# A change to a kernel

A Trainium2 kernel in raw Bass. Each change is traced through the code before it is run; then its result is given, and at the end why.

## The inputs

The reference program's inputs, by name, type and shape:

~~~text
x: float32 [8, 256, 128]
ctx_768: float32 [8, 256, 96]
L0_xattn_Wq: float32 [128, 128]
L0_xattn_Wk: float32 [128, 96]
L0_xattn_Wv: float32 [128, 96]
L0_xattn_Wo: float32 [128, 128]
L0_ffn_gate_w: float32 [128, 8]
L0_ffn_gate_b: float32 [8]
L0_ffn_sw1: float32 [1, 128, 256]
L0_ffn_sb1: float32 [1, 256]
L0_ffn_sw2: float32 [1, 128, 128]
L0_ffn_sb2: float32 [1, 128]
L0_ffn_rw1: float32 [8, 128, 256]
L0_ffn_rb1: float32 [8, 256]
L0_ffn_rw2: float32 [8, 128, 128]
L0_ffn_rb2: float32 [8, 128]
~~~

## The kernel

This version passes the check below. Parts that the changes do not touch are left out, as marked.

~~~python
from contextlib import ExitStack
import concourse.bass as bass
from concourse import mybir
F32 = mybir.dt.float32
F32R = mybir.dt.float32r
ALU = mybir.AluOpType
ACT = mybir.ActivationFunctionType
X = mybir.AxisListType.X
P = 128
EPS = 1e-5
def xattn_moe_kernel(nc, x, ctx, wq, wk, wv, wo, gate_w, gate_b, sw1, sb1, sw2, sb2, rw1, rb1, rw2, rb2, out):
    B, S, D = x.shape
    DC = ctx.shape[2]
    E = rw1.shape[0]
    NX = E + 1
    FF = rw2.shape[1]
    IB = S // P
    CB = 2
    TC = CB * IB
    N = TC * P
    C = B // CB
    assert D == P and FF == P and N == 512 and NX % 3 == 0
    with ExitStack() as stack:
        def sb(name, shape, dt=F32):
            return stack.enter_context(nc.sbuf_tensor(name, shape, dt))
        def sem(name):
            return stack.enter_context(nc.semaphore(name))
        bank = [stack.enter_context(nc.psum_tensor(f"bank{i}", [P, 512], F32)) for i in range(8)]
        x_sb = sb("x_sb", [P, B * IB, D])
        ctx_sb = sb("ctx_sb", [P, B * IB, DC])
# ... lines 31 to 33 left out
        b1_rows = sb("b1_rows", [NX, 2 * FF])
# ... lines 35 to 37 left out
        gate_b_col = sb("gate_b_col", [P, 1])
        ident = sb("ident", [P, P])
        mean_of_partitions = sb("mean_of_partitions", [P, P])
# ... lines 41 to 45 left out
        qk_w = sb("qk_w", [P, DC])
        vo_w = sb("vo_w", [DC, D])
        b1_cols = sb("b1_cols", [P, 2, NX])
# ... lines 49 to 56 left out
        xn = sb("xn", [P, 2, TC, D])
        xn_t = sb("xn_t", [P, N])
        ctx_t = sb("ctx_t", [DC, N])
        t_sb = sb("t_sb", [DC, N])
        v_sb = sb("v_sb", [P, C, TC, D])
# ... lines 62 to 64 left out
        sim_mv = sb("sim_mv", [P, CB, 2])
        sim_avg = sb("sim_avg", [P, CB, 2])
# ... lines 67 to 69 left out
        prob = sb("prob", [P, CB, IB, S])
        row_sum = sb("row_sum", [P, CB, IB])
        row_inv = sb("row_inv", [P, CB, IB])
        prob_t = sb("prob_t", [P, CB, IB, S])
        x1 = sb("x1", [P, B * IB, D])
        logits_t = sb("logits_t", [E, N])
        logits = sb("logits", [P, TC, E])
# ... lines 77 to 84 left out
        cw_parts = sb("cw_parts", [P, TC, 2, E])
        x2_head = sb("x2_head", [P, C, N], F32R)
        x2_rest = sb("x2_rest", [P, C, N], F32R)
        cw_t = sb("cw_t", [P, C, N], F32R)
# ... lines 89 to 95 left out
        attn_w_in, ffn_w_in, small_in, stored = sem("attn_w_in"), sem("ffn_w_in"), sem("small_in"), sem("stored")
        ident_ready, consts_ready, pool_order = sem("ident_ready"), sem("consts_ready"), sem("pool_order")
        w_heads, w_rests = sem("w_heads"), sem("w_rests")
        setup_ps, setup_sb = sem("setup_ps"), sem("setup_sb")
        dve_order = sem("dve_order")
        ln_var, ln_r, xn_ready = [sem("ln1_var"), sem("ln2_var")], [sem("ln1_r"), sem("ln2_r")], [sem("xn1_ready"), sem("xn2_ready")]
        xnt_ps, xnt_sb, ctxt_ps, ctxt_sb = sem("xnt_ps"), sem("xnt_sb"), sem("ctxt_ps"), sem("ctxt_sb")
        t_ps, t_ready, v_ps, v_ready = sem("t_ps"), sem("t_ready"), sem("v_ps"), sem("v_ready")
        sim_ps, simstat_sb, simavg_ps, simavg_sb = sem("sim_ps"), sem("simstat_sb"), sem("simavg_ps"), sem("simavg_sb")
        simvar_sb, simr_sb, negmax_sb = sem("simvar_sb"), sem("simr_sb"), sem("negmax_sb")
        prob_sb, probt_ps, probt_sb, attn_ps, x1_ready = sem("prob_sb"), sem("probt_ps"), sem("probt_sb"), sem("attn_ps"), sem("x1_ready")
        x2t_ps, x2_head_sb, x2_rest_sb = sem("x2t_ps"), sem("x2_head_sb"), sem("x2_rest_sb")
        lgt_ps, lgt_sb, lg_ps, lg_sb = sem("lgt_ps"), sem("lgt_sb"), sem("lg_ps"), sem("lg_sb")
        gz_sb, gexp_sb, cw_sb, cwt_ps, cwt_sb = sem("gz_sb"), sem("gexp_sb"), sem("cw_sb"), sem("cwt_ps"), sem("cwt_sb")
# ... lines 110 to 116 left out
            return slice(TC * c, TC * (c + 1))
        def per_token(v, shape):
            return v.unsqueeze(2).broadcast_to(shape)
        HID, CW_B, OUT_B, BU, BV, BW = bank[0:3], bank[3], bank[4], bank[5], bank[6], bank[7]
        GROUPS = [(0, 1), (1, 3), (3, 6), (6, NX)]
        ORDER_OF_SPLITS = 2
        def splits_for(e):
            return ORDER_OF_SPLITS + 2 * (1 + next(g for g, (lo, hi) in enumerate(GROUPS) if lo <= e < hi))
# ... lines 125 to 165 left out
        def _(pool):
            order = [0]
            def wait_own(ins):
                order[0] += 1
                ins.then_inc(pool_order, 1)
                pool.wait_ge(pool_order, order[0])
            def rstd(which, c):
                pool.wait_ge(ln_var[which], c + 1)
                if c >= 1:
                    pool.wait_ge(xn_ready[which], c)
                pool.tensor_tensor(ln_rstd[:, which, :], ln_veps[:, which, :], minus_half[:, 0:TC], ALU.pow).then_inc(ln_r[which], 1)
            def scores_rstd(c):
                pool.wait_ge(simvar_sb, c + 1)
                if c >= 1:
                    pool.wait_ge(prob_sb, CB * c)
                pool.tensor_tensor(sim_r[:, :], sim_veps[:, :], minus_half[:, 0:CB], ALU.pow).then_inc(simr_sb, 1)
            def split_rests(lo, hi):
                for k, (head, rest, whole) in enumerate(split_list()):
                    if lo <= k < hi:
                        pool.wait_ge(w_heads, k + 1)
                        pool.tensor_tensor(rest, whole, head.bitcast(F32), ALU.subtract).then_inc(w_rests, 1)
# ... lines 187 to 206 left out
                wait_own(pool.affine_select(out=pick_f[:, :, :], in_=pick_f[:, :, :], compare_op=ALU.not_equal, fill=1.0,
                                            base=base, pattern=[[-1, E], [0, P]], channel_multiplier=1))
            scores_rstd(0)
            split_rests(0, 4)
            rstd(1, 0)
            pool.tensor_copy(pick[:, :, :], pick_f[:, :, :]).then_inc(consts_ready, 1)
            split_rests(4, 8)
            for c in range(C):
                for e in range(NX):
                    if e == 0 and c == 0:
                        split_rests(8, 10)
                    if e == 2 and c + 1 < C:
                        scores_rstd(c + 1)
                    if e == 5 and c + 2 < C:
                        rstd(0, c + 2)
                    if e == 6 and c + 1 < C:
                        rstd(1, c + 1)
                    expert_rest(c, e)
        @block.scalar
        def _(scalar):
            copy = scalar.copy
            def xn_copy(c):
                scalar.wait_ge(xnt_ps, c + 1)
                if c >= 1:
                    scalar.wait_ge(t_ps, c)
                copy(xn_t[:, :], BU[:, :]).then_inc(xnt_sb, 1)
            def ctx_copy(c):
                scalar.wait_ge(ctxt_ps, c + 1)
                if c >= 1:
                    scalar.wait_ge(sim_ps, CB * c)
                copy(ctx_t[:, :], BV[0:DC, :]).then_inc(ctxt_sb, 1)
            def t_copy(c):
                scalar.wait_ge(t_ps, c + 1)
                if c >= 1:
                    scalar.wait_ge(sim_ps, CB * c)
                copy(t_sb[:, :], BU[0:DC, :]).then_inc(t_ready, 1)
            def v_copy(c):
                scalar.wait_ge(v_ps, c + 1)
                copy(v_sb[:, c].rearrange("p t d -> p (t d)"), BV[:, :]).then_inc(v_ready, 1)
            def exponentials(c):
                scalar.wait_ge(negmax_sb, c + 1)
                if c >= 1:
                    scalar.wait_ge(probt_ps, CB * c)
                    scalar.wait_ge(x1_ready, c)
                for j in range(CB):
                    for i in range(IB):
                        last = scalar.activation(prob[:, j, i, :], (BW, BU)[j][:, i * S:(i + 1) * S], ACT.Exp,
                                                 bias=neg_max[:, j, i:i + 1], scale=sim_r[:, j:j + 1],
                                                 accum_out=row_sum[:, j, i:i + 1])
                    last.then_inc(prob_sb, 1)
            def prob_copy(m):
                j = m % CB
                scalar.wait_ge(probt_ps, m + 1)
                if m >= CB:
                    scalar.wait_ge(attn_ps, m // CB)
                copy(prob_t[:, j].rearrange("p k q -> p (k q)"), (BV, BW)[j][:, :]).then_inc(probt_sb, 1)
            def x2_heads(c):
                scalar.wait_ge(x2t_ps, c + 1)
                copy(x2_head[:, c, :], BW[:, :]).then_inc(x2_head_sb, 1)
            def logits_bias(c):
                scalar.wait_ge(lgt_ps, c + 1)
                if c >= 1:
                    scalar.wait_ge(lg_ps, c)
                scalar.activation(logits_t[:, :], BW[0:E, :], ACT.Identity, bias=gate_b_col[0:E, :]).then_inc(lgt_sb, 1)
            def logits_copy(c):
                scalar.wait_ge(lg_ps, c + 1)
                if c >= 1:
                    scalar.wait_ge(gz_sb, c)
                copy(logits[:, :, :].rearrange("p t e -> p (t e)"), BW[:, 0:TC * E]).then_inc(lg_sb, 1)
            def router_exp(c):
                scalar.wait_ge(gz_sb, c + 1)
                if c >= 1:
                    scalar.wait_ge(cw_sb, c)
                scalar.activation(g_exp[:, :, :], g_z[:, :, :], ACT.Exp).then_inc(gexp_sb, 1)
            def cw_copy(c):
                scalar.wait_ge(cwt_ps, c + 1)
                if c == 0:
                    scalar.wait_ge(consts_ready, 2 + E)
                copy(cw_t[0:2 * E, c, :], BV[0:2 * E, :]).then_inc(cwt_sb, 1)
            def split_heads(lo, hi):
                for k, (head, _, whole) in enumerate(split_list()):
                    if lo <= k < hi:
                        copy(head, whole).then_inc(w_heads, 1)
            def expert_silu(c, e):
                n, k = NX * c + e, e % 3
# ... lines 292 to 295 left out
            def expert_head(n):
                k = n % 3
                scalar.wait_ge(act_sb, n + 1)
                if n >= 3:
                    scalar.wait_ge(y_ps, n - 2)
                copy(act_head[:, k, :], act[:, k, :]).then_inc(head_sb, 1)
# ... lines 302 to 315 left out
            t_copy(0)
            scalar.wait_ge(small_in, 16 * 7)
            scalar.wait_ge(setup_ps, 4)
            copy(b1_cols[:, :, :].rearrange("p h e -> p (h e)"), bank[3][:, 0:2 * NX]).then_inc(setup_sb, 1)
            split_heads(0, 2)
            scalar.wait_ge(ffn_w_in, 64)
            split_heads(2, 6)
            exponentials(0)
            prob_copy(0)
            prob_copy(1)
            split_heads(6, 10)
            xn_copy(1)
            ctx_copy(1)
            x2_heads(0)
            t_copy(1)
            v_copy(1)
            logits_bias(0)
            logits_copy(0)
            router_exp(0)
            for c in range(C):
                for e in range(NX):
                    nxt, nxt2 = c + 1 < C, c + 2 < C
                    if e == 2 and c >= 1:
                        out_bias(c - 1)
                    expert_silu(c, e)
                    if NX * c + e >= 1:
                        expert_head(NX * c + e - 1)
                    if e == 0:
                        cw_copy(c)
                    if e == 3 and nxt:
                        exponentials(c + 1)
                    if e == 4 and nxt:
                        prob_copy(CB * (c + 1))
                        prob_copy(CB * (c + 1) + 1)
                    if e == 7:
                        if nxt2:
                            xn_copy(c + 2)
                            ctx_copy(c + 2)
                        if nxt:
                            x2_heads(c + 1)
                    if e == 8:
                        if nxt2:
                            t_copy(c + 2)
                            v_copy(c + 2)
                        if nxt:
                            logits_bias(c + 1)
                            logits_copy(c + 1)
                            router_exp(c + 1)
            expert_head(NX * C - 1)
            out_bias(C - 1)
        @block.vector
        def _(dve):
            order = [0]
            def own(ins):
                order[0] += 1
                return ins.then_inc(dve_order, 1)
            def wait_own():
                dve.wait_ge(dve_order, order[0])
            def ln_statistics(which, c, src):
                for i in range(TC):
                    own(dve.bn_stats(ln_stats[:, which, i, :], src[:, TC * c + i, :]))
                wait_own()
                for i in range(TC):
                    own(dve.bn_aggr(ln_mv[:, which, i, :], ln_stats[:, which, i, :]))
                wait_own()
                if c >= 1:
                    dve.wait_ge(ln_r[which], c)
                dve.tensor_scalar(ln_veps[:, which, :], ln_mv[:, which, :, 1], EPS, None, ALU.add).then_inc(ln_var[which], 1)
            def ln_normalise(which, c, src, transposed):
                dve.wait_ge(ln_r[which], c + 1)
                if c >= 1:
                    dve.wait_ge(transposed, c)
                for i in range(TC):
                    last = dve.tensor_scalar(xn[:, which, i, :], src[:, TC * c + i, :], ln_mv[:, which, i, 0:1],
                                             ln_rstd[:, which, i:i + 1], ALU.subtract, ALU.mult)
                last.then_inc(xn_ready[which], 1)
            def scores_statistics(m):
                j = m % CB
                scores = (BW, BU)[j]
                dve.wait_ge(sim_ps, m + 1)
                own(dve.tensor_reduce(row_max[:, j, :], scores[:, :].rearrange("p (i k) -> p i k", i=IB), X, ALU.max))
                own(dve.bn_stats(sim_stats[:, j, :], scores[:, :]))
                wait_own()
                own(dve.bn_aggr(sim_mv[:, j, :], sim_stats[:, j, :]))
            def scores_squares(c):
                wait_own()
                own(dve.tensor_tensor(sim_sq[:, :], sim_mv[:, :, 0], sim_mv[:, :, 0], ALU.mult))
                wait_own()
                dve.tensor_tensor(sim_mv[:, :, 1], sim_sq[:, :], sim_mv[:, :, 1], ALU.add).then_inc(simstat_sb, 1)
            def scores_variance(c):
                dve.wait_ge(simavg_ps, c + 1)
                dve.tensor_copy(sim_avg[:, :, :].rearrange("p j k -> p (j k)"), BV[:, 0:2 * CB]).then_inc(simavg_sb, 1)
                dve.wait_ge(simavg_sb, c + 1)
                own(dve.tensor_tensor(sim_sq[:, :], sim_avg[:, :, 0], sim_avg[:, :, 0], ALU.mult))
                wait_own()
                dve.scalar_tensor_tensor(sim_veps[:, :], sim_avg[:, :, 1], EPS, sim_sq[:, :],
                                         ALU.add, ALU.subtract).then_inc(simvar_sb, 1)
            def scores_scale(c):
                dve.wait_ge(simr_sb, c + 1)
                for j in range(CB):
                    last = dve.tensor_scalar(neg_max[:, j, :], row_max[:, j, :], sim_r[:, j:j + 1], -1.0, ALU.mult, ALU.mult)
                last.then_inc(negmax_sb, 1)
            def residual(c):
                dve.wait_ge(prob_sb, CB * (c + 1))
                own(dve.reciprocal(row_inv[:, :, :], row_sum[:, :, :]))
                wait_own()
                dve.wait_ge(attn_ps, c + 1)
                for i in range(TC):
                    last = dve.scalar_tensor_tensor(x1[:, TC * c + i, :], BU[:, i * D:(i + 1) * D],
                                                    row_inv[:, i // IB, i % IB:i % IB + 1], x_sb[:, TC * c + i, :],
                                                    ALU.mult, ALU.add)
                last.then_inc(x1_ready, 1)
            def second_statistics(c):
                dve.wait_ge(x1_ready, c + 1)
                ln_statistics(1, c, x1)
            def x2_rests(c):
                dve.wait_ge(x2_head_sb, c + 1)
                dve.tensor_tensor(x2_rest[:, c, :], BW[:, :], x2_head[:, c, :].bitcast(F32), ALU.subtract).then_inc(x2_rest_sb, 1)
            full = [P, TC, E]
            def router_logits(c):
                dve.wait_ge(lg_sb, c + 1)
                own(dve.tensor_reduce(g_max[:, :], logits[:, :, :], X, ALU.max))
                wait_own()
                if c >= 1:
                    dve.wait_ge(gexp_sb, c)
                dve.tensor_tensor(g_z[:, :, :], logits[:, :, :], per_token(g_max[:, :], full), ALU.subtract).then_inc(gz_sb, 1)
# ... lines 442 to 486 left out
            def final(c):
                dve.wait_ge(tok_ps, c + 1)
                rows = x1[:, tiles(c), :].rearrange("p t d -> p (t d)")
                dve.tensor_tensor(rows, CW_B[:, :], rows, ALU.add).then_inc(final_sb, 1)
# ... lines 491 to 498 left out
            scores_scale(0)
            dve.wait_ge(consts_ready, 1 + E)
            residual(0)
            second_statistics(0)
            ln_normalise(1, 0, x1, x2t_ps)
            x2_rests(0)
            router_logits(0)
            router_weights(0)
            dve.wait_ge(setup_sb, 4)
            for c in range(C):
                for e in range(NX):
                    nxt, nxt2 = c + 1 < C, c + 2 < C
                    if e == 3 and c >= 1:
                        final(c - 1)
                    if e == 2 and nxt:
                        scores_variance(c + 1)
                    expert_gate(c, e)
                    if e == 0 and nxt:
                        scores_statistics(CB * (c + 1))
                    if e == 1 and nxt:
                        scores_statistics(CB * (c + 1) + 1)
                        scores_squares(c + 1)
                    if e == 2 and nxt:
                        scores_scale(c + 1)
                    if e == 4 and nxt2:
                        dve.wait_ge(x_in[c + 2], 16)
                        ln_statistics(0, c + 2, x_sb)
                    if e == 5 and nxt2:
                        ln_normalise(0, c + 2, x_sb, xnt_ps)
                    if e == 5 and nxt:
                        residual(c + 1)
                        second_statistics(c + 1)
                    if e == 6 and nxt:
                        ln_normalise(1, c + 1, x1, x2t_ps)
                    if e == 7 and nxt:
                        x2_rests(c + 1)
                    if e == 8 and nxt:
                        router_logits(c + 1)
                        router_weights(c + 1)
            final(C - 1)
        @block.tensor
        def _(pe):
            def mm(dst, lhs, rhs, start=True, stop=True):
                return pe.matmul(dst, lhs, rhs, start=start, stop=stop, skip_group_check=True)
            def transpose_x(c):
                pe.wait_ge(xn_ready[0], c + 1)
                if c >= 1:
                    pe.wait_ge(x1_ready, c)
                for i in range(TC):
                    last = pe.transpose(BU[:, i * P:(i + 1) * P], xn[:, 0, i, :], ident[:, :])
                last.then_inc(xnt_ps, 1)
            def transpose_ctx(c):
                pe.wait_ge(ctx_in[c], 16)
                if c >= 1:
                    pe.wait_ge(probt_sb, CB * c - 1)
                for i in range(TC):
                    last = pe.transpose(BV[0:DC, i * P:(i + 1) * P], ctx_sb[:, TC * c + i, :], ident[:, :])
                last.then_inc(ctxt_ps, 1)
            def project_q(c):
                pe.wait_ge(xnt_sb, c + 1)
                mm(BU[0:DC, :], qk_w[:, :], xn_t[:, :]).then_inc(t_ps, 1)
            def project_v(c):
                pe.wait_ge(ctxt_sb, c + 1)
                for i in range(TC):
                    last = mm(BV[:, i * D:(i + 1) * D], ctx_t[:, i * P:(i + 1) * P], vo_w[:, :])
                last.then_inc(v_ps, 1)
            def scores(c):
                pe.wait_ge(t_ready, c + 1)
                pe.wait_ge(ctxt_sb, c + 1)
                if c >= 1:
                    pe.wait_ge(lg_sb, c)
                for j in range(CB):
                    for i in range(IB):
                        q = (IB * j + i) * P
                        last = mm((BW, BU)[j][:, i * S:(i + 1) * S], t_sb[:, q:q + P], ctx_t[:, j * S:(j + 1) * S])
                    last.then_inc(sim_ps, 1)
            def scores_average(c):
                pe.wait_ge(simstat_sb, c + 1)
                if c == 0:
                    pe.wait_ge(consts_ready, 1)
                    pe.wait_ge(v_ready, 1)
                else:
                    pe.wait_ge(cwt_sb, c)
                mm(BV[:, 0:2 * CB], mean_of_partitions[:, :], sim_mv[:, :, :].rearrange("p j k -> p (j k)")).then_inc(simavg_ps, 1)
            def transpose_prob(c):
                pe.wait_ge(prob_sb, CB * (c + 1))
                for j in range(CB):
                    for k in range(IB):
                        for i in range(IB):
                            last = pe.transpose((BV, BW)[j][:, k * S + i * P:k * S + (i + 1) * P],
                                                prob[:, j, i, k * P:(k + 1) * P], ident[:, :])
                    last.then_inc(probt_ps, 1)
            def attend(c):
                pe.wait_ge(v_ready, c + 1)
                for j in range(CB):
                    pe.wait_ge(probt_sb, CB * c + j + 1)
                    for i in range(IB):
                        for k in range(IB):
                            last = mm(BU[:, (IB * j + i) * D:(IB * j + i + 1) * D], prob_t[:, j, k, i * P:(i + 1) * P],
                                      v_sb[:, c, IB * j + k, :], start=k == 0, stop=k == IB - 1)
                last.then_inc(attn_ps, 1)
            def transpose_x2(c):
                pe.wait_ge(xn_ready[1], c + 1)
                pe.wait_ge(probt_sb, CB * (c + 1))
                for i in range(TC):
                    last = pe.transpose(BW[:, i * P:(i + 1) * P], xn[:, 1, i, :], ident[:, :])
                last.then_inc(x2t_ps, 1)
            def router(c):
                pe.wait_ge(x2_head_sb, c + 1)
                pe.wait_ge(x2_rest_sb, c + 1)
                if c == 0:
                    pe.wait_ge(w_rests, 1)
                parts = [(g, xs) for g in (gate_head, gate_rest) for xs in (x2_head, x2_rest)]
                for k, (g, xs) in enumerate(parts):
                    last = mm(BW[:, :], g[:, :], xs[:, c, :], start=k == 0, stop=k == 3)
                last.then_inc(lgt_ps, 1)
            def transpose_logits(c):
                pe.wait_ge(lgt_sb, c + 1)
                for i in range(TC):
                    last = pe.transpose(BW[:, i * E:(i + 1) * E], logits_t[:, i * P:(i + 1) * P], ident[0:E, 0:E])
                last.then_inc(lg_ps, 1)
            def transpose_cw(c):
                pe.wait_ge(cw_sb, c + 1)
                pe.wait_ge(v_ready, min(c + 2, C))
                for i in range(TC):
                    last = pe.transpose(BV[0:2 * E, i * P:(i + 1) * P], cw_parts[:, i].rearrange("p h e -> p (h e)"), ident[:, :])
                last.then_inc(cwt_ps, 1)
            def hidden(c, e, half):
                n = NX * c + e
# ... lines 628 to 634 left out
                mm(dst[:, :], w1_head[:, e, cols], x2_rest[:, c, :], False, False)
                mm(dst[:, :], w1_rest[:, e, cols], x2_head[:, c, :], False, True).then_inc((a_ps, b_ps)[half], 1)
            def spread_cw(c, e):
                if E * c + e > 1:
                    pe.wait_ge(scaled_sb, E * c + e - 1)
                if e == 1:
                    pe.wait_ge(cwt_sb, c + 1)
                if e == 3 and c >= 1:
                    pe.wait_ge(final_sb, c)
                mm(CW_B[:, :], pick[:, e - 1, :], cw_t[:, c, :]).then_inc(cw_ps, 1)
            def down(n):
# ... lines 646 to 648 left out
                if e == 0 and c >= 1:
                    pe.wait_ge(outt_sb, c)
                if e == 1:
                    mm(OUT_B[:, :], b2_head[:, :], cw_t[:, c, :], False, False)
                    mm(OUT_B[:, :], b2_rest[:, :], cw_t[:, c, :], False, False)
                mm(OUT_B[:, :], w2_head[:, e, :], act_head[:, k, :], e == 0, False)
                mm(OUT_B[:, :], w2_head[:, e, :], act_rest[:, k, :], False, False)
                mm(OUT_B[:, :], w2_rest[:, e, :], act_head[:, k, :], False, e == NX - 1).then_inc(y_ps, 1)
            def to_tokens(c, cw_used):
                pe.wait_ge(outt_sb, c + 1)
                pe.wait_ge(scaled_sb, cw_used)
                for i in range(TC):
                    last = pe.transpose(CW_B[:, i * P:(i + 1) * P], out_t[:, i * P:(i + 1) * P], ident[:, :])
                last.then_inc(tok_ps, 1)
# ... lines 663 to 671 left out
            project_v(0)
            project_q(0)
            scores(0)
            pe.wait_ge(small_in, 16 * 7)
            for h in range(2):
                last = pe.transpose(bank[3][:, h * NX:(h + 1) * NX], b1_rows[:, h * FF:(h + 1) * FF], ident[0:NX, 0:NX])
            last.then_inc(setup_ps, 1)
            scores_average(0)
            transpose_prob(0)
            attend(0)
            transpose_x(1)
            transpose_ctx(1)
            transpose_x2(0)
            project_q(1)
            project_v(1)
            router(0)
            transpose_logits(0)
            pe.wait_ge(setup_sb, 4)
            for c in range(C):
                for e in range(NX):
                    n = NX * c + e
# ... lines 693 to 696 left out
                    if e == 3 and c >= 1:
                        to_tokens(c - 1, E * c + e - 1)
                    hidden(c, e, 1)
                    if e == 0 and nxt:
                        scores(c + 1)
                    if e == 1:
                        if c == 0:
                            pe.wait_ge(consts_ready, 3 + E)
                    if e == 4 and nxt:
                        transpose_prob(c + 1)
                    if e == 7:
                        if nxt2:
                            transpose_x(c + 2)
                            transpose_ctx(c + 2)
                        if nxt:
                            transpose_x2(c + 1)
                    if e == 8:
                        if nxt2:
                            project_q(c + 2)
                            project_v(c + 2)
                        if nxt:
                            router(c + 1)
                    if e == 0:
                        transpose_cw(c)
                    if 1 <= e and e != 3:
                        spread_cw(c, e)
                    if e == 1 and nxt:
                        scores_average(c + 1)
                    if n >= 2:
                        down(n - 2)
                    if e == 3:
                        spread_cw(c, e)
                    if e == 5 and nxt:
                        attend(c + 1)
                    if e == 8 and nxt:
                        transpose_logits(c + 1)
            down(NX * C - 2)
            down(NX * C - 1)
            to_tokens(C - 1, E * C)
_INS = ['x', 'ctx_768', 'L0_xattn_Wq', 'L0_xattn_Wk', 'L0_xattn_Wv', 'L0_xattn_Wo', 'L0_ffn_gate_w', 'L0_ffn_gate_b',
        'L0_ffn_sw1', 'L0_ffn_sb1', 'L0_ffn_sw2', 'L0_ffn_sb2', 'L0_ffn_rw1', 'L0_ffn_rb1', 'L0_ffn_rw2', 'L0_ffn_rb2']
_OUTS = [((8, 256, 128), 'float32')]
def kernel(**inputs):
# ... lines 740 to 745 left out
    for name in _INS:
        a = _np.ascontiguousarray(inputs[name])
        arrays[f"in_{name}_dram"] = a
        args.append(nc.dram_tensor(f"in_{name}_dram", a.shape, _mybir.dt.from_np(a.dtype), kind="ExternalInput").ap())
    for i, (shape, dtype) in enumerate(_OUTS):
        dt = _mybir.dt.from_np(_np.dtype(dtype))
        args.append(nc.dram_tensor(f"out_{i}_dram", shape, dt, kind="ExternalOutput").ap())
# ... lines 753 to 757 left out
~~~

## The check

Each version is built for the chip and then run in the instruction-level simulator with its race detector on. The run must end, and the outputs must be finite and agree with the reference within bounds. A version can fail by a data race, a semaphore race, a deadlock, NaN or inf, wrong values, a read of memory that it has not written, or a refusal by the build. The simulator fills memory that was never written with NaN and refuses most reads of bytes that still belong to an earlier tile.

## Change 1, to the kernel above

~~~diff
--- before.py
+++ after.py
@@ -117,7 +117,9 @@
             return slice(TC * c, TC * (c + 1))
         def per_token(v, shape):
             return v.unsqueeze(2).broadcast_to(shape)
-        HID, CW_B, OUT_B, BU, BV, BW = bank[0:3], bank[3], bank[4], bank[5], bank[6], bank[7]
+        HID, CW_B, OUT_B, PROB, LATE = bank[0:3], bank[3], bank[4], bank[5:7], bank[7]
+        def early(c):
+            return bank[3:5] if c == 1 else PROB
         GROUPS = [(0, 1), (1, 3), (3, 6), (6, NX)]
         ORDER_OF_SPLITS = 2
         def splits_for(e):
@@ -207,21 +209,24 @@
                 wait_own(pool.affine_select(out=pick_f[:, :, :], in_=pick_f[:, :, :], compare_op=ALU.not_equal, fill=1.0,
                                             base=base, pattern=[[-1, E], [0, P]], channel_multiplier=1))
             scores_rstd(0)
-            split_rests(0, 4)
+            split_rests(0, 2)
             rstd(1, 0)
+            split_rests(2, 6)
+            scores_rstd(1)
             pool.tensor_copy(pick[:, :, :], pick_f[:, :, :]).then_inc(consts_ready, 1)
-            split_rests(4, 8)
             for c in range(C):
                 for e in range(NX):
                     if e == 0 and c == 0:
+                        split_rests(6, 8)
+                    if e == 2 and c == 0:
                         split_rests(8, 10)
-                    if e == 2 and c + 1 < C:
-                        scores_rstd(c + 1)
-                    if e == 5 and c + 2 < C:
+                    if e == 1 and c + 2 < C:
                         rstd(0, c + 2)
-                    if e == 6 and c + 1 < C:
+                    if e == 4 and c + 1 < C:
                         rstd(1, c + 1)
                     expert_rest(c, e)
+                    if e == 8 and c + 2 < C:
+                        scores_rstd(c + 2)
         @block.scalar
         def _(scalar):
             copy = scalar.copy
@@ -229,20 +234,20 @@
                 scalar.wait_ge(xnt_ps, c + 1)
                 if c >= 1:
                     scalar.wait_ge(t_ps, c)
-                copy(xn_t[:, :], BU[:, :]).then_inc(xnt_sb, 1)
+                copy(xn_t[:, :], early(c)[0][:, :]).then_inc(xnt_sb, 1)
             def ctx_copy(c):
                 scalar.wait_ge(ctxt_ps, c + 1)
                 if c >= 1:
                     scalar.wait_ge(sim_ps, CB * c)
-                copy(ctx_t[:, :], BV[0:DC, :]).then_inc(ctxt_sb, 1)
+                copy(ctx_t[:, :], early(c)[1][0:DC, :]).then_inc(ctxt_sb, 1)
             def t_copy(c):
                 scalar.wait_ge(t_ps, c + 1)
                 if c >= 1:
                     scalar.wait_ge(sim_ps, CB * c)
-                copy(t_sb[:, :], BU[0:DC, :]).then_inc(t_ready, 1)
+                copy(t_sb[:, :], early(c)[0][0:DC, :]).then_inc(t_ready, 1)
             def v_copy(c):
                 scalar.wait_ge(v_ps, c + 1)
-                copy(v_sb[:, c].rearrange("p t d -> p (t d)"), BV[:, :]).then_inc(v_ready, 1)
+                copy(v_sb[:, c].rearrange("p t d -> p (t d)"), early(c)[1][:, :]).then_inc(v_ready, 1)
             def exponentials(c):
                 scalar.wait_ge(negmax_sb, c + 1)
                 if c >= 1:
@@ -250,7 +255,7 @@
                     scalar.wait_ge(x1_ready, c)
                 for j in range(CB):
                     for i in range(IB):
-                        last = scalar.activation(prob[:, j, i, :], (BW, BU)[j][:, i * S:(i + 1) * S], ACT.Exp,
+                        last = scalar.activation(prob[:, j, i, :], early(c)[j][:, i * S:(i + 1) * S], ACT.Exp,
                                                  bias=neg_max[:, j, i:i + 1], scale=sim_r[:, j:j + 1],
                                                  accum_out=row_sum[:, j, i:i + 1])
                     last.then_inc(prob_sb, 1)
@@ -259,20 +264,20 @@
                 scalar.wait_ge(probt_ps, m + 1)
                 if m >= CB:
                     scalar.wait_ge(attn_ps, m // CB)
-                copy(prob_t[:, j].rearrange("p k q -> p (k q)"), (BV, BW)[j][:, :]).then_inc(probt_sb, 1)
+                copy(prob_t[:, j].rearrange("p k q -> p (k q)"), PROB[j][:, :]).then_inc(probt_sb, 1)
             def x2_heads(c):
                 scalar.wait_ge(x2t_ps, c + 1)
-                copy(x2_head[:, c, :], BW[:, :]).then_inc(x2_head_sb, 1)
+                copy(x2_head[:, c, :], LATE[:, :]).then_inc(x2_head_sb, 1)
             def logits_bias(c):
                 scalar.wait_ge(lgt_ps, c + 1)
                 if c >= 1:
                     scalar.wait_ge(lg_ps, c)
-                scalar.activation(logits_t[:, :], BW[0:E, :], ACT.Identity, bias=gate_b_col[0:E, :]).then_inc(lgt_sb, 1)
+                scalar.activation(logits_t[:, :], LATE[0:E, :], ACT.Identity, bias=gate_b_col[0:E, :]).then_inc(lgt_sb, 1)
             def logits_copy(c):
                 scalar.wait_ge(lg_ps, c + 1)
                 if c >= 1:
                     scalar.wait_ge(gz_sb, c)
-                copy(logits[:, :, :].rearrange("p t e -> p (t e)"), BW[:, 0:TC * E]).then_inc(lg_sb, 1)
+                copy(logits[:, :, :].rearrange("p t e -> p (t e)"), LATE[:, 0:TC * E]).then_inc(lg_sb, 1)
             def router_exp(c):
                 scalar.wait_ge(gz_sb, c + 1)
                 if c >= 1:
@@ -282,7 +287,7 @@
                 scalar.wait_ge(cwt_ps, c + 1)
                 if c == 0:
                     scalar.wait_ge(consts_ready, 2 + E)
-                copy(cw_t[0:2 * E, c, :], BV[0:2 * E, :]).then_inc(cwt_sb, 1)
+                copy(cw_t[0:2 * E, c, :], LATE[0:2 * E, :]).then_inc(cwt_sb, 1)
             def split_heads(lo, hi):
                 for k, (head, _, whole) in enumerate(split_list()):
                     if lo <= k < hi:
@@ -316,22 +321,23 @@
             t_copy(0)
             scalar.wait_ge(small_in, 16 * 7)
             scalar.wait_ge(setup_ps, 4)
-            copy(b1_cols[:, :, :].rearrange("p h e -> p (h e)"), bank[3][:, 0:2 * NX]).then_inc(setup_sb, 1)
+            copy(b1_cols[:, :, :].rearrange("p h e -> p (h e)"), bank[0][:, 0:2 * NX]).then_inc(setup_sb, 1)
+            xn_copy(1)
+            ctx_copy(1)
             split_heads(0, 2)
-            scalar.wait_ge(ffn_w_in, 64)
-            split_heads(2, 6)
             exponentials(0)
             prob_copy(0)
             prob_copy(1)
-            split_heads(6, 10)
-            xn_copy(1)
-            ctx_copy(1)
-            x2_heads(0)
             t_copy(1)
             v_copy(1)
+            scalar.wait_ge(ffn_w_in, 64)
+            split_heads(2, 6)
+            x2_heads(0)
+            split_heads(6, 10)
             logits_bias(0)
             logits_copy(0)
             router_exp(0)
+            exponentials(1)
             for c in range(C):
                 for e in range(NX):
                     nxt, nxt2 = c + 1 < C, c + 2 < C
@@ -340,27 +346,31 @@
                     expert_silu(c, e)
                     if NX * c + e >= 1:
                         expert_head(NX * c + e - 1)
-                    if e == 0:
-                        cw_copy(c)
-                    if e == 3 and nxt:
+                    if e == 0 and c == 0:
+                        cw_copy(0)
+                    if e == 0 and nxt and c >= 1:
                         exponentials(c + 1)
-                    if e == 4 and nxt:
+                    if e == 1 and nxt:
                         prob_copy(CB * (c + 1))
                         prob_copy(CB * (c + 1) + 1)
-                    if e == 7:
+                    if e == 4:
                         if nxt2:
                             xn_copy(c + 2)
                             ctx_copy(c + 2)
                         if nxt:
                             x2_heads(c + 1)
-                    if e == 8:
+                    if e == 5:
                         if nxt2:
                             t_copy(c + 2)
                             v_copy(c + 2)
                         if nxt:
                             logits_bias(c + 1)
-                            logits_copy(c + 1)
-                            router_exp(c + 1)
+                    if e == 6 and nxt:
+                        logits_copy(c + 1)
+                    if e == 7 and nxt:
+                        router_exp(c + 1)
+                    if e == 8 and nxt:
+                        cw_copy(c + 1)
             expert_head(NX * C - 1)
             out_bias(C - 1)
         @block.vector
@@ -391,7 +401,7 @@
                 last.then_inc(xn_ready[which], 1)
             def scores_statistics(m):
                 j = m % CB
-                scores = (BW, BU)[j]
+                scores = early(m // CB)[j]
                 dve.wait_ge(sim_ps, m + 1)
                 own(dve.tensor_reduce(row_max[:, j, :], scores[:, :].rearrange("p (i k) -> p i k", i=IB), X, ALU.max))
                 own(dve.bn_stats(sim_stats[:, j, :], scores[:, :]))
@@ -404,7 +414,7 @@
                 dve.tensor_tensor(sim_mv[:, :, 1], sim_sq[:, :], sim_mv[:, :, 1], ALU.add).then_inc(simstat_sb, 1)
             def scores_variance(c):
                 dve.wait_ge(simavg_ps, c + 1)
-                dve.tensor_copy(sim_avg[:, :, :].rearrange("p j k -> p (j k)"), BV[:, 0:2 * CB]).then_inc(simavg_sb, 1)
+                dve.tensor_copy(sim_avg[:, :, :].rearrange("p j k -> p (j k)"), LATE[:, 0:2 * CB]).then_inc(simavg_sb, 1)
                 dve.wait_ge(simavg_sb, c + 1)
                 own(dve.tensor_tensor(sim_sq[:, :], sim_avg[:, :, 0], sim_avg[:, :, 0], ALU.mult))
                 wait_own()
@@ -412,6 +422,8 @@
                                          ALU.add, ALU.subtract).then_inc(simvar_sb, 1)
             def scores_scale(c):
                 dve.wait_ge(simr_sb, c + 1)
+                if c >= 1:
+                    dve.wait_ge(prob_sb, CB * c)
                 for j in range(CB):
                     last = dve.tensor_scalar(neg_max[:, j, :], row_max[:, j, :], sim_r[:, j:j + 1], -1.0, ALU.mult, ALU.mult)
                 last.then_inc(negmax_sb, 1)
@@ -421,7 +433,7 @@
                 wait_own()
                 dve.wait_ge(attn_ps, c + 1)
                 for i in range(TC):
-                    last = dve.scalar_tensor_tensor(x1[:, TC * c + i, :], BU[:, i * D:(i + 1) * D],
+                    last = dve.scalar_tensor_tensor(x1[:, TC * c + i, :], LATE[:, i * D:(i + 1) * D],
                                                     row_inv[:, i // IB, i % IB:i % IB + 1], x_sb[:, TC * c + i, :],
                                                     ALU.mult, ALU.add)
                 last.then_inc(x1_ready, 1)
@@ -430,7 +442,7 @@
                 ln_statistics(1, c, x1)
             def x2_rests(c):
                 dve.wait_ge(x2_head_sb, c + 1)
-                dve.tensor_tensor(x2_rest[:, c, :], BW[:, :], x2_head[:, c, :].bitcast(F32), ALU.subtract).then_inc(x2_rest_sb, 1)
+                dve.tensor_tensor(x2_rest[:, c, :], LATE[:, :], x2_head[:, c, :].bitcast(F32), ALU.subtract).then_inc(x2_rest_sb, 1)
             full = [P, TC, E]
             def router_logits(c):
                 dve.wait_ge(lg_sb, c + 1)
@@ -501,7 +513,12 @@
             residual(0)
             second_statistics(0)
             ln_normalise(1, 0, x1, x2t_ps)
+            scores_statistics(CB)
             x2_rests(0)
+            scores_statistics(CB + 1)
+            scores_squares(1)
+            scores_variance(1)
+            scores_scale(1)
             router_logits(0)
             router_weights(0)
             dve.wait_ge(setup_sb, 4)
@@ -510,31 +527,33 @@
                     nxt, nxt2 = c + 1 < C, c + 2 < C
                     if e == 3 and c >= 1:
                         final(c - 1)
-                    if e == 2 and nxt:
-                        scores_variance(c + 1)
+                    if e == 8 and nxt2:
+                        scores_variance(c + 2)
                     expert_gate(c, e)
-                    if e == 0 and nxt:
-                        scores_statistics(CB * (c + 1))
-                    if e == 1 and nxt:
-                        scores_statistics(CB * (c + 1) + 1)
-                        scores_squares(c + 1)
-                    if e == 2 and nxt:
-                        scores_scale(c + 1)
-                    if e == 4 and nxt2:
+                    if e == 0 and nxt2:
                         dve.wait_ge(x_in[c + 2], 16)
                         ln_statistics(0, c + 2, x_sb)
-                    if e == 5 and nxt2:
+                    if e == 1 and nxt2:
                         ln_normalise(0, c + 2, x_sb, xnt_ps)
-                    if e == 5 and nxt:
+                    if e == 3 and nxt:
                         residual(c + 1)
                         second_statistics(c + 1)
+                    if e == 4 and nxt:
+                        ln_normalise(1, c + 1, x1, x2t_ps)
+                    if e == 5 and nxt:
+                        x2_rests(c + 1)
                     if e == 6 and nxt:
-                        ln_normalise(1, c + 1, x1, x2t_ps)
-                    if e == 7 and nxt:
-                        x2_rests(c + 1)
-                    if e == 8 and nxt:
                         router_logits(c + 1)
-                        router_weights(c + 1)
+                    if e == 6 and nxt2:
+                        scores_statistics(CB * (c + 2))
+                    if e == 7:
+                        if nxt:
+                            router_weights(c + 1)
+                        if nxt2:
+                            scores_statistics(CB * (c + 2) + 1)
+                            scores_squares(c + 2)
+                    if e == 8 and nxt2:
+                        scores_scale(c + 2)
             final(C - 1)
         @block.tensor
         def _(pe):
@@ -542,66 +561,68 @@
                 return pe.matmul(dst, lhs, rhs, start=start, stop=stop, skip_group_check=True)
             def transpose_x(c):
                 pe.wait_ge(xn_ready[0], c + 1)
-                if c >= 1:
-                    pe.wait_ge(x1_ready, c)
-                for i in range(TC):
-                    last = pe.transpose(BU[:, i * P:(i + 1) * P], xn[:, 0, i, :], ident[:, :])
+                if c >= 2:
+                    pe.wait_ge(probt_sb, CB * c - 1)
+                for i in range(TC):
+                    last = pe.transpose(early(c)[0][:, i * P:(i + 1) * P], xn[:, 0, i, :], ident[:, :])
                 last.then_inc(xnt_ps, 1)
             def transpose_ctx(c):
                 pe.wait_ge(ctx_in[c], 16)
-                if c >= 1:
-                    pe.wait_ge(probt_sb, CB * c - 1)
-                for i in range(TC):
-                    last = pe.transpose(BV[0:DC, i * P:(i + 1) * P], ctx_sb[:, TC * c + i, :], ident[:, :])
+                if c >= 2:
+                    pe.wait_ge(probt_sb, CB * c)
+                for i in range(TC):
+                    last = pe.transpose(early(c)[1][0:DC, i * P:(i + 1) * P], ctx_sb[:, TC * c + i, :], ident[:, :])
                 last.then_inc(ctxt_ps, 1)
             def project_q(c):
                 pe.wait_ge(xnt_sb, c + 1)
-                mm(BU[0:DC, :], qk_w[:, :], xn_t[:, :]).then_inc(t_ps, 1)
+                mm(early(c)[0][0:DC, :], qk_w[:, :], xn_t[:, :]).then_inc(t_ps, 1)
             def project_v(c):
                 pe.wait_ge(ctxt_sb, c + 1)
                 for i in range(TC):
-                    last = mm(BV[:, i * D:(i + 1) * D], ctx_t[:, i * P:(i + 1) * P], vo_w[:, :])
+                    last = mm(early(c)[1][:, i * D:(i + 1) * D], ctx_t[:, i * P:(i + 1) * P], vo_w[:, :])
                 last.then_inc(v_ps, 1)
             def scores(c):
                 pe.wait_ge(t_ready, c + 1)
                 pe.wait_ge(ctxt_sb, c + 1)
-                if c >= 1:
-                    pe.wait_ge(lg_sb, c)
+                pe.wait_ge(v_ready, c + 1)
                 for j in range(CB):
                     for i in range(IB):
                         q = (IB * j + i) * P
-                        last = mm((BW, BU)[j][:, i * S:(i + 1) * S], t_sb[:, q:q + P], ctx_t[:, j * S:(j + 1) * S])
+                        last = mm(early(c)[j][:, i * S:(i + 1) * S], t_sb[:, q:q + P], ctx_t[:, j * S:(j + 1) * S])
                     last.then_inc(sim_ps, 1)
             def scores_average(c):
                 pe.wait_ge(simstat_sb, c + 1)
                 if c == 0:
                     pe.wait_ge(consts_ready, 1)
-                    pe.wait_ge(v_ready, 1)
+                elif c == 1:
+                    pe.wait_ge(lg_sb, 1)
                 else:
                     pe.wait_ge(cwt_sb, c)
-                mm(BV[:, 0:2 * CB], mean_of_partitions[:, :], sim_mv[:, :, :].rearrange("p j k -> p (j k)")).then_inc(simavg_ps, 1)
+                mm(LATE[:, 0:2 * CB], mean_of_partitions[:, :], sim_mv[:, :, :].rearrange("p j k -> p (j k)")).then_inc(simavg_ps, 1)
             def transpose_prob(c):
                 pe.wait_ge(prob_sb, CB * (c + 1))
                 for j in range(CB):
                     for k in range(IB):
                         for i in range(IB):
-                            last = pe.transpose((BV, BW)[j][:, k * S + i * P:k * S + (i + 1) * P],
+                            last = pe.transpose(PROB[j][:, k * S + i * P:k * S + (i + 1) * P],
                                                 prob[:, j, i, k * P:(k + 1) * P], ident[:, :])
                     last.then_inc(probt_ps, 1)
             def attend(c):
                 pe.wait_ge(v_ready, c + 1)
+                if c >= 1:
+                    pe.wait_ge(cwt_sb, c)
                 for j in range(CB):
                     pe.wait_ge(probt_sb, CB * c + j + 1)
                     for i in range(IB):
                         for k in range(IB):
-                            last = mm(BU[:, (IB * j + i) * D:(IB * j + i + 1) * D], prob_t[:, j, k, i * P:(i + 1) * P],
+                            last = mm(LATE[:, (IB * j + i) * D:(IB * j + i + 1) * D], prob_t[:, j, k, i * P:(i + 1) * P],
                                       v_sb[:, c, IB * j + k, :], start=k == 0, stop=k == IB - 1)
                 last.then_inc(attn_ps, 1)
             def transpose_x2(c):
                 pe.wait_ge(xn_ready[1], c + 1)
-                pe.wait_ge(probt_sb, CB * (c + 1))
-                for i in range(TC):
-                    last = pe.transpose(BW[:, i * P:(i + 1) * P], xn[:, 1, i, :], ident[:, :])
+                pe.wait_ge(x1_ready, c + 1)
+                for i in range(TC):
+                    last = pe.transpose(LATE[:, i * P:(i + 1) * P], xn[:, 1, i, :], ident[:, :])
                 last.then_inc(x2t_ps, 1)
             def router(c):
                 pe.wait_ge(x2_head_sb, c + 1)
@@ -610,18 +631,20 @@
                     pe.wait_ge(w_rests, 1)
                 parts = [(g, xs) for g in (gate_head, gate_rest) for xs in (x2_head, x2_rest)]
                 for k, (g, xs) in enumerate(parts):
-                    last = mm(BW[:, :], g[:, :], xs[:, c, :], start=k == 0, stop=k == 3)
+                    last = mm(LATE[:, :], g[:, :], xs[:, c, :], start=k == 0, stop=k == 3)
                 last.then_inc(lgt_ps, 1)
             def transpose_logits(c):
                 pe.wait_ge(lgt_sb, c + 1)
                 for i in range(TC):
-                    last = pe.transpose(BW[:, i * E:(i + 1) * E], logits_t[:, i * P:(i + 1) * P], ident[0:E, 0:E])
+                    last = pe.transpose(LATE[:, i * E:(i + 1) * E], logits_t[:, i * P:(i + 1) * P], ident[0:E, 0:E])
                 last.then_inc(lg_ps, 1)
             def transpose_cw(c):
                 pe.wait_ge(cw_sb, c + 1)
-                pe.wait_ge(v_ready, min(c + 2, C))
-                for i in range(TC):
-                    last = pe.transpose(BV[0:2 * E, i * P:(i + 1) * P], cw_parts[:, i].rearrange("p h e -> p (h e)"), ident[:, :])
+                pe.wait_ge(lg_sb, c + 1)
+                if c == 0:
+                    pe.wait_ge(simavg_sb, 2)
+                for i in range(TC):
+                    last = pe.transpose(LATE[0:2 * E, i * P:(i + 1) * P], cw_parts[:, i].rearrange("p h e -> p (h e)"), ident[:, :])
                 last.then_inc(cwt_ps, 1)
             def hidden(c, e, half):
                 n = NX * c + e
@@ -635,7 +658,9 @@
                 mm(dst[:, :], w1_head[:, e, cols], x2_rest[:, c, :], False, False)
                 mm(dst[:, :], w1_rest[:, e, cols], x2_head[:, c, :], False, True).then_inc((a_ps, b_ps)[half], 1)
             def spread_cw(c, e):
-                if E * c + e > 1:
+                if E * c + e == 1:
+                    pe.wait_ge(prob_sb, 2 * CB)
+                else:
                     pe.wait_ge(scaled_sb, E * c + e - 1)
                 if e == 1:
                     pe.wait_ge(cwt_sb, c + 1)
@@ -649,6 +674,8 @@
                 if e == 0 and c >= 1:
                     pe.wait_ge(outt_sb, c)
                 if e == 1:
+                    if c == 0:
+                        pe.wait_ge(w_rests, 2)
                     mm(OUT_B[:, :], b2_head[:, :], cw_t[:, c, :], False, False)
                     mm(OUT_B[:, :], b2_rest[:, :], cw_t[:, c, :], False, False)
                 mm(OUT_B[:, :], w2_head[:, e, :], act_head[:, k, :], e == 0, False)
@@ -672,20 +699,22 @@
             project_v(0)
             project_q(0)
             scores(0)
+            transpose_x(1)
+            transpose_ctx(1)
             pe.wait_ge(small_in, 16 * 7)
             for h in range(2):
-                last = pe.transpose(bank[3][:, h * NX:(h + 1) * NX], b1_rows[:, h * FF:(h + 1) * FF], ident[0:NX, 0:NX])
+                last = pe.transpose(bank[0][:, h * NX:(h + 1) * NX], b1_rows[:, h * FF:(h + 1) * FF], ident[0:NX, 0:NX])
             last.then_inc(setup_ps, 1)
             scores_average(0)
+            project_q(1)
+            project_v(1)
             transpose_prob(0)
             attend(0)
-            transpose_x(1)
-            transpose_ctx(1)
+            scores(1)
             transpose_x2(0)
-            project_q(1)
-            project_v(1)
             router(0)
             transpose_logits(0)
+            scores_average(1)
             pe.wait_ge(setup_sb, 4)
             for c in range(C):
                 for e in range(NX):
@@ -697,39 +726,41 @@
                     if e == 3 and c >= 1:
                         to_tokens(c - 1, E * c + e - 1)
                     hidden(c, e, 1)
-                    if e == 0 and nxt:
-                        scores(c + 1)
-                    if e == 1:
-                        if c == 0:
-                            pe.wait_ge(consts_ready, 3 + E)
-                    if e == 4 and nxt:
-                        transpose_prob(c + 1)
-                    if e == 7:
+                    if e == 4:
                         if nxt2:
                             transpose_x(c + 2)
                             transpose_ctx(c + 2)
                         if nxt:
                             transpose_x2(c + 1)
-                    if e == 8:
+                    if e == 5:
                         if nxt2:
                             project_q(c + 2)
                             project_v(c + 2)
                         if nxt:
                             router(c + 1)
-                    if e == 0:
-                        transpose_cw(c)
+                    if e == 6:
+                        if nxt:
+                            transpose_logits(c + 1)
+                        if nxt2:
+                            scores(c + 2)
+                    if e == 8 and nxt:
+                        transpose_cw(c + 1)
+                    if e == 8 and nxt2:
+                        scores_average(c + 2)
+                    if e == 0 and c == 0:
+                        transpose_cw(0)
+                    if c == 0 and e == 1:
+                        pe.wait_ge(consts_ready, 3 + E)
                     if 1 <= e and e != 3:
                         spread_cw(c, e)
-                    if e == 1 and nxt:
-                        scores_average(c + 1)
                     if n >= 2:
                         down(n - 2)
                     if e == 3:
                         spread_cw(c, e)
-                    if e == 5 and nxt:
+                    if e == 1 and nxt:
+                        transpose_prob(c + 1)
+                    if e == 2 and nxt:
                         attend(c + 1)
-                    if e == 8 and nxt:
-                        transpose_logits(c + 1)
             down(NX * C - 2)
             down(NX * C - 1)
             to_tokens(C - 1, E * C)
~~~

### Trace

1. Inventory, in diff order.
 - Banks: BU, BV, BW become PROB = banks 5, 6 and LATE = bank 7; `early(c)` is banks 3, 4 for c = 1, else PROB.
 - Pool: `split_rests` is regrouped, `scores_rstd(1)` comes before the loop, `rstd` moves to e = 1 and e = 4, `scores_rstd(c + 2)` to e = 8.
 - Scalar: bank operands renamed; b1 copy reads bank 0; block-1 attention moves into the prologue; exponentials to e = 0, prob copies to e = 1, x2 heads to e = 4, logits to e = 5 and 6, router exp to 7, cw copy to 8.
 - Vector: `scores_scale` gains a `prob_sb` wait; block-1 scores enter the prologue; residual goes to e = 3, second normalise to 4, x2 rests to 5, router to 6 and 7, scores to 6, 7 and 8.
 - Tensor: waits replaced in the transposes, scores, average and cw; `attend`, `spread_cw` and `down` gain waits; prologue and loop are reordered.

2. Sizes: B = 8, CB = 2, so C = 4; IB = 2, TC = 4, N = 512; E = 8, NX = 9. No SBUF buffer grows. Every renamed bank is fp32 [128, 512], reached by TensorE, ScalarE or VectorE only, so the operands stay legal.

3. Can block 1 overwrite live data in banks 3 and 4? The b1 transposes move to bank 0, and PE does `pe.wait_ge(setup_sb, 4)` before the expert loop. In bank 3, `project_q(1)` waits `xnt_sb >= 2`; in bank 4, `project_v(1)` waits `ctxt_sb >= 2`; `scores(1)` waits `t_ready >= 2` and `v_ready >= 2`. The first CW_B write, `spread_cw(0, 1)`, waits `prob_sb >= 4`, after all four exponentials of block 1. `down(0)` first writes bank 4 at n = 2, behind that wait on the same in-order queue. These hand-overs close.

4. PROB: `scores(0)` now waits `v_ready >= 1`, so V in bank 6 has been copied. `transpose_prob(0)` waits `prob_sb >= 2`. `transpose_prob(1)` follows `attend(0)`, which waited `probt_sb >= 2`. For c = 2, `transpose_x` waits `probt_sb >= 3` for bank 5 and `transpose_ctx` waits 4 for bank 6. Both banks are drained.

5. LATE: `scores_average(1)` waits `lg_sb >= 1`; `transpose_cw(0)` waits `simavg_sb >= 2`; `attend(1)` waits `cwt_sb >= 1`; `transpose_x2(1)` waits `x1_ready >= 2`; `transpose_cw(1)` waits `lg_sb >= 2`; `scores_average(2)` waits `cwt_sb >= 2`. `attend(2)` comes after the sim_avg copy through simvar, simr, negmax, prob and probt. The chain of bank 7 is ordered.

6. Does the prologue complete? Vector's `scores_statistics(2)` needs `sim_ps >= 3`; PE issues `scores(1)` after `attend(0)`, with scalar's `t_copy(1)` and `v_copy(1)` behind `prob_copy(1)`. `scores_variance(1)` needs `simavg_ps >= 2`, hence `lg_sb >= 1`, which scalar gives before `router_exp(0)`. Pool's `scores_rstd(1)` needs `w_heads >= 6`, given before `x2_heads(0)`. The vector prologue lines that normalise block 1 are left out, so their place before `scores_average(0)` cannot be read; nothing printed makes a cycle.

7. Shared scalars: `scores_scale(1)` writes `neg_max` after `prob_sb >= 2`, and `scores_rstd(1)` writes `sim_r` after the same count. `sim_mv` is rewritten for block 2 only after vector waited `simavg_ps >= 2`. Closed.

8. Loop, c = 0, e = 0 to 3. PE `transpose_cw(0)` needs `cw_sb >= 1`, from the vector prologue. At e = 1 `transpose_prob(1)` needs `prob_sb >= 4`, given before scalar's loop. At e = 2 `attend(1)` needs `probt_sb` 3 and 4, from scalar at e = 1. Vector's `residual(1)` at e = 3 then has `attn_ps >= 2`. No cycle.

9. Loop, c = 0, e = 4: which side moves first, PE or vector? PE issues `hidden` halves 0 and 1, `transpose_x(2)`, `transpose_ctx(2)`, then `transpose_x2(1)`, whose first line is `pe.wait_ge(xn_ready[1], c + 1)`, here at least 2. Only after that block comes `if 1 <= e and e != 3: spread_cw(c, e)`. Vector runs `expert_gate(0, 4)` and only then `ln_normalise(1, 1, x1, x2t_ps)`, which raises `xn_ready[1]` to 2. So PE's `spread_cw(0, 4)` stands behind a vector instruction that stands behind `expert_gate(0, 4)`.

10. Does `expert_gate(0, 4)` need `spread_cw(0, 4)`? Its body is left out, so the printed counts have to answer. CW_B is one bank, and `spread_cw(c, e)` waits `scaled_sb >= E * c + e - 1`: all earlier spreads consumed. The closing `to_tokens(C - 1, E * C)` needs `scaled_sb >= 32`, and after its loop vector runs only `final(C - 1)`, so the last gate must consume the last spread if the multiply is vector's. GpSimd cannot reach PSUM, as the Trainium skill's PSUM page says, and the printed scalar loop offers no alternative source for the factor. The weight varies along the token axis, so it is not a per-partition scale operand. A gate lagging by one expert would need a trailing gate call, and none is printed. Gate e therefore depends on spread e.

11. The earlier schedule agrees: `ln_normalise(1, c + 1)` sat at vector e = 6 while `transpose_x2(c + 1)` sat at PE e = 7, so PE had already issued spread 6 when it waited. The new code puts both at e = 4 and removes that one-expert lag. The cycle is: PE waits `xn_ready[1] >= 2`; vector waits for `cw_ps` from spread 4; spread 4 is later on PE's queue. ScalarE and Pool can produce neither event.

12. The same shape recurs at e = 5: PE's `router(1)` waits `x2_rest_sb >= 2` before `spread_cw(0, 5)`, while vector issues `x2_rests(1)` after `expert_gate(0, 5)`. At e = 8 the placement is sound: `scores_variance(2)` precedes `expert_gate(0, 8)` and `router_weights(1)` is at e = 7.

13. Weighing: bank reuse is guarded throughout the printed lines, so a race is not the expected result. The earliest fault is the PE and vector cycle at c = 0, e = 4, independent of timing, with the e = 5 cycle behind it. The only reservation is the unseen gate body, narrowed by the counts in step 10. The forecast is a hang in the first expert loop.

Verdict before the run: it deadlocks (chance of passing: 8 in 100).

### Result

The version deadlocked.

~~~text
DeadlockException: Deadlock detected!
simulate(): machine quiescent with 7 timeline(s) still parked — deadlock:
  Core 0: DVE waits for PE, PE waits for DVE.
  Core 0: DVE is stuck at I-876 (TensorTensor, kernel.py:492): cw_ps (Sem160) is 3 and must be >= 4. PE I-1568 (Matmult, kernel.py:561) would add 1, but comes 5 instructions after I-1562, where PE is stuck; 28 more instructions would add to it.
  Core 0: PE is stuck at I-1562 (EventSemaphore, just before kernel.py:625): xn2_ready (Sem125) is 1 and must be >= 2. DVE I-886 (TensorScalarPtr, kernel.py:399) would add 1, but comes 7 instructions after I-876, where DVE is stuck; 2 more instructions would add to it.
  Core 0: SP is stuck at I-77 (DMACopy, kernel.py:165): final_sb (Sem170) is 0 and must be >= 1. DVE I-1020 (TensorTensor, kernel.py:502) would add 1, but comes 86 instructions after I-876, where DVE is stuck; 3 more instructions would add to it.
  Core 0: PL is stuck at I-167 (EventSemaphore, just before kernel.py:194): head_sb (Sem164) is 4 and must be >= 5. ACT I-385 (TensorCopy, kernel.py:306) would add 1, but comes 4 instructions after I-379, where ACT is stuck; 31 more instructions would add to it.
  Core 0: ACT is stuck at I-379 (TensorCopy, kernel.py:270): x2t_ps (Sem146) is 1 and must be >= 2. PE I-1566 (Matmult, kernel.py:625) would add 1, but comes 4 instructions after I-1562, where PE is stuck; 2 more instructions would add to it.
~~~

## Trying a fix

Step 9 found it, with step 10's dependence: DVE at kernel.py:492 has cw_ps 3 and needs 4, PE before kernel.py:625 has xn2_ready 1 and needs 2. Issuing each spread before the attention blocks breaks both this cycle and step 12's at e = 5.

~~~diff
--- before.py
+++ after.py
@@ -727,4 +727,8 @@
                         to_tokens(c - 1, E * c + e - 1)
                     hidden(c, e, 1)
+                    if c == 0 and e == 1:
+                        pe.wait_ge(consts_ready, 3 + E)
+                    if 1 <= e and e != 3:
+                        spread_cw(c, e)
                     if e == 4:
                         if nxt2:
@@ -750,8 +754,4 @@
                     if e == 0 and c == 0:
                         transpose_cw(0)
-                    if c == 0 and e == 1:
-                        pe.wait_ge(consts_ready, 3 + E)
-                    if 1 <= e and e != 3:
-                        spread_cw(c, e)
                     if n >= 2:
                         down(n - 2)
~~~

Spread 4 now waits only for `scaled_sb` 3, already reached, so gate 4 can finish and `ln_normalise(1, 1)` can follow; spread 5 likewise precedes `router(1)`. At e = 8 the spread needs only gate 7, so `scores_average(2)` still reaches the vector queue. `CW_B` keeps its waits and order. The remaining risk is a later race or cycle that the hang hid, perhaps through left-out waits in the gate, `hidden` or `router_weights`. Chance of passing: 77 in 100.

The patched version passed the check.

The run confirms that the reordered queues complete in the simulator; the patched version was not run on a chip. The patch cures the cycle and keeps the change's schedule, but the moved attention blocks now also wait for the spread's `scaled_sb` count. No run tested the e = 5, 6 or 8 order alone. At e = 3 the spread keeps its slot after `down(n - 2)`; no printed attention block stands in that slot. That `scaled_sb` had already reached 3 was inferred: no printed line raises that count.

## Why change 1 failed

The rule comes from the message and the code: an in-order queue does not pass its own unmet wait, so a wait must not stand ahead of an instruction on which its own increment depends. Before the change one expert of lag protected these lines: the normalise ran at e = 6 and the transpose at e = 7.

A chip would probably hang too (not run): the debugging page of the Trainium skill names an unsatisfiable set of semaphore waits as a cause of hangs.

The trace in hindsight. The forecast was right. Steps 9 to 11 decided it and hold. Step 1 is loose where it says that block-1 attention moves into the prologue: its scores and exponentials do, but `transpose_prob(1)`, its prob copies and `attend(1)` stay in the loop, as step 8 has it.

Step 10 inferred the unseen `expert_gate` from printed counts, with `scaled_sb >= 32` recounting as E * C = 8 * 4; the DVE line of the message settles that doubt for the order that matters. Step 9 also took the first `hidden` half from left-out lines.

The second fault in step 12 was never reached by the failing run. The patched version lacks it: at e = 5 `spread_cw(c, e)` now comes before `router(c + 1)`.

To carry over. When work is moved on in-order queues, check for each wait whether the instruction that satisfies it depends, through whatever queues, on something that the waiting queue issues only after that wait.
